# A change to a kernel

A Trainium2 kernel in raw Bass. Each change is traced through the code before it is run; then its result is given, and at the end why.

## The inputs

From the reference program:

~~~python
kernel_name = 'mk_audio_tower_d4_tok_audfeat512_r4_8f405a'
~~~

The reference program's inputs, by name, type and shape:

~~~text
x: float32 [64, 250, 24]
L0_tok_W: float32 [128, 120]
L0_tok_b: float32 [128]
L0_tok_gamma: float32 [128]
L0_tok_beta: float32 [128]
L0_attn_Lambda_re: float32 [128, 64]
L0_attn_Lambda_im: float32 [128, 64]
L0_attn_P: float32 [128, 64, 2]
L0_attn_B: float32 [128, 64, 2]
L0_attn_C: float32 [128, 64, 2]
L0_attn_D: float32 [128]
L0_attn_log_step: float32 [128]
L0_ffn_W_router: float32 [128, 32]
L0_ffn_b_router: float32 [32]
L0_ffn_W_up: float32 [8, 128, 341]
L0_ffn_b_up: float32 [8, 341]
L0_ffn_W_down: float32 [32, 341, 128]
L0_ffn_b_down: float32 [32, 128]
L1_attn_li_Win: float32 [128, 128]
L1_attn_li_Wrec: float32 [128, 128]
L1_attn_li_tau: float32 [128]
L1_attn_li_b: float32 [128]
L1_attn_li_Wout: float32 [128, 128]
L1_attn_re_Wq: float32 [128, 128]
L1_attn_re_Wk: float32 [128, 128]
L1_attn_re_Wv: float32 [128, 128]
L1_attn_re_Wo: float32 [128, 128]
L1_attn_re_bo: float32 [128]
L1_attn_re_theta: float32 [8]
L1_attn_re_gnw: float32 [128]
L1_attn_re_gnb: float32 [128]
L1_attn_la_Wq: float32 [128, 128]
L1_attn_la_bq: float32 [128]
L1_attn_la_Wk: float32 [128, 128]
L1_attn_la_bk: float32 [128]
L1_attn_la_Wv: float32 [128, 128]
L1_attn_la_bv: float32 [128]
L1_attn_la_Wo: float32 [128, 128]
L1_attn_la_bo: float32 [128]
L1_attn_rt_W1: float32 [32, 128]
L1_attn_rt_b1: float32 [32]
L1_attn_rt_W2: float32 [3, 32]
L1_attn_rt_b2: float32 [3]
L1_attn_fusion_w: float32 [3]
L1_attn_ln_w: float32 [128]
L1_attn_ln_b: float32 [128]
L1_ffn_gate_w: float32 [128, 16]
L1_ffn_w1: float32 [16, 128, 512]
L1_ffn_b1: float32 [16, 512]
L1_ffn_w2: float32 [16, 512, 128]
L1_ffn_b2: float32 [16, 128]
L1_ffn_sw1: float32 [128, 512]
L1_ffn_sb1: float32 [512]
L1_ffn_sw2: float32 [512, 128]
L1_ffn_sb2: float32 [128]
L2_attn_W_slow: float32 [2576, 128]
L2_attn_W_out: float32 [128, 512]
L2_attn_ln_gamma: float32 [128]
L2_attn_ln_beta: float32 [128]
L2_ffn_Wg: float32 [128, 8]
L2_ffn_W1: float32 [8, 128, 256]
L2_ffn_b1: float32 [8, 256]
L2_ffn_W2: float32 [8, 256, 128]
L2_ffn_b2: float32 [8, 128]
L3_attn_pos_emb: float32 [1, 511, 128]
L3_attn_Wq: float32 [128, 128]
L3_attn_bq: float32 [128]
L3_attn_Wk: float32 [128, 128]
L3_attn_bk: float32 [128]
L3_attn_Wv: float32 [128, 128]
L3_attn_bv: float32 [128]
L3_attn_Wp: float32 [128, 128]
L3_attn_bp: float32 [128]
L3_attn_Wo: float32 [128, 128]
L3_attn_bo: float32 [128]
L3_attn_pos_bias_u: float32 [8, 16]
L3_attn_pos_bias_v: float32 [8, 16]
L3_ffn_Wg: float32 [128, 16]
L3_ffn_bg: float32 [16]
L3_ffn_We: float32 [16, 128, 128]
L3_ffn_be: float32 [16, 128]
~~~

## The kernel

This version passes the check below. Parts that the changes do not touch are left out, as marked.

~~~python
import concourse.bass as bass
from concourse import mybir
from contextlib import ExitStack, contextmanager
F32 = mybir.dt.float32
BF16 = mybir.dt.bfloat16
I32 = mybir.dt.int32
U32 = mybir.dt.uint32
ALU = mybir.AluOpType
ACT = mybir.ActivationFunctionType
AX = mybir.AxisListType
B = 64
TIN = 250
# ... lines 13 to 26 left out
        self.eng, self.sem, self.n = eng, sem, 0
# ... lines 28 to 31 left out
class Stage:
# ... lines 33 to 43 left out
    def ps(self, name, shape, dt=F32):
        return self.ctx.enter_context(self.nc.psum_tensor(f"{self.name}_{name}", shape, dt))
    def sem(self, name):
        s = self.ctx.enter_context(self.nc.semaphore(f"{self.name}_{name}"))
        self.sems.append(s)
        return s
# ... lines 50 to 72 left out
def consts_stage(nc, st, ident):
    ready = st.sem("ident_ready")
    with st.step() as block:
        @block.gpsimd
        def _(pool):
            nc.gpsimd.memset(ident[:], 0.0).then_inc(ready, 1)
# ... lines 79 to 82 left out
def tok_stage(nc, c, x, W, b, gamma, beta, H):
    K = CTX * DIN
    NG, NB = NT // CT, 3
    with Stage(nc, "tok") as st:
# ... lines 87 to 93 left out
        acc = st.ps("acc", [D, 4 * D])
# ... lines 95 to 99 left out
        s_in = [st.sem(f"loaded{i}") for i in range(NB)]
        s_tp = st.sem("transposed")
        s_cp = st.sem("copied")
        s_mm = st.sem("multiplied")
        s_h = st.sem("h_ready")
        s_own = st.sem("own")
# ... lines 106 to 111 left out
        V = nc.vector
        with st.step() as block:
            @block.sync
            def _(sp):
                sp.dma_start(wn[:], W[:, :]).then_inc(s_w, 16)
# ... lines 117 to 129 left out
            def _(pe):
                pe.wait_ge(s_w, 64)
                nc.tensor.transpose(tp[0][:, 0, :], wn[:], c.ident[:]).then_inc(s_tp, 1)
# ... lines 133 to 222 left out
def ln_stage(nc, c, name, src, dst, dstT, second=None):
    NG, NB = NT // CT, 5
    with Stage(nc, name) as st:
# ... lines 226 to 233 left out
        s_in = [st.sem(f"loaded{q}") for q in range(NB)]
# ... lines 235 to 237 left out
        s_own = st.sem("own")
        s_x = st.sem("x_ready")
        s_tp = st.sem("transposed")
        s_cp = st.sem("xT_ready")
# ... lines 242 to 247 left out
        V = nc.vector
# ... lines 249 to 261 left out
        with st.step() as block:
# ... lines 263 to 337 left out
            def _(act):
                def roots(q):
                    k = q % NB
                    act.wait_ge(s_mv[k], q // NB + 1)
                    nc.scalar.activation(rstd[k][:], mv[k][:, :, 1], ACT.Sqrt, bias=epsc[:, 0:1]).then_inc(s_sq, 1)
                def roots_z(q):
                    k = q % NB
                    act.wait_ge(s_vz, q + 1)
                    nc.scalar.activation(rstd[k][:], mv[k][:, :, 1], ACT.Sqrt, bias=epsc[:, 0:1]).then_inc(s_qz, 1)
                def turned(q):
                    for g in range(2):
                        act.wait_ge(s_tp, 2 * q + g + 1)
                        nc.scalar.activation(xT[q % NB][:, 4 * g:4 * g + 4, :], tp[2 * (q % 2) + g][:, :, 0:HT], ACT.Copy).then_inc(s_cp, 1)
# ... lines 351 to 374 left out
SC = 8
# ... lines 376 to 388 left out
def s4_kernel_stage(nc, c, Lre, Lim, P, Bm, C, Dv, log_step, cos, sin, dre, dim, kpad):
    with Stage(nc, "s4k") as st:
# ... lines 391 to 411 left out
        s_in = st.sem("loaded")
        s_own = st.sem("own")
# ... lines 414 to 419 left out
        with st.step() as block:
# ... lines 421 to 436 left out
            def _(act):
                act.wait_ge(s_in, 16 * 15)
                nc.scalar.activation(ls[:], ls[:], ACT.Exp, scale=-1.0).then_inc(s_act, 1)
# ... lines 440 to 472 left out
            def _(pe):
                pe.wait_ge(s_q, 1)
                for k in range(11):
                    nc.tensor.transpose(tps[k // 4][:, k % 4, :], q[:, k, :, :].rearrange("p a n -> p (a n)"),
                                        c.ident[:]).then_inc(s_tp, 1)
        with nc.Fori(0, SN // SC) as i, st.step() as block:
            full = [D, SC, T]
            @block.vector
            def _(dve):
# ... lines 482 to 496 left out
                for k in range(2):
                    dve.wait_ge(s_mm, SC * 2 * (k + 1))
# ... lines 499 to 508 left out
        with st.step() as block:
            @block.vector
            def _(dve):
# ... lines 512 to 516 left out
                W = [x[:] for x in w]
# ... lines 518 to 540 left out
                V.tensor_tensor(W[6], s(1), W[6], ALU.subtract).then_inc(s_r, 1)
# ... lines 542 to 555 left out
def s4_conv_stage(nc, c, kpad, H, h_out, xn, xnT):
    NG, NB = NT // CT, 3
    with Stage(nc, "s4c") as st:
        U = st.sb("U", [HT, B, 2, D])
# ... lines 560 to 569 left out
        s_own = st.sem("own")
# ... lines 571 to 577 left out
        V = nc.vector
# ... lines 579 to 592 left out
        with st.step() as block:
# ... lines 594 to 630 left out
            def _(act):
                def roots(q):
                    act.wait_ge(s_mv, q + 1)
                    nc.scalar.activation(rstd[q % 2][:], mv[q % 2][:, :, 1], ACT.Sqrt, bias=epsc[:, 0:1]).then_inc(s_sq, 1)
                roots(0)
                for q in range(NG):
                    if q + 1 < NG:
                        roots(q + 1)
                    for g in range(2):
                        act.wait_ge(s_fl, 2 * q + g + 1)
                        nc.scalar.activation(Uf[:, CT * q + 4 * g:CT * q + 4 * g + 4, :], fl[2 * (q % 2) + g][:], ACT.Copy).then_inc(s_fc, 1)
# ... lines 642 to 662 left out
    with Stage(nc, "lnf") as st:
# ... lines 664 to 672 left out
        s_own = st.sem("own")
# ... lines 674 to 677 left out
        s_cp = st.sem("xT_ready")
        s_fr = st.sem("slot_free")
        V = nc.vector
        tiles = lambda t, q: t.rearrange("(j p) d -> p j d", p=HT)[:, CT * q:CT * q + CT, :]
        with st.step() as block:
# ... lines 683 to 722 left out
            def _(act):
                def roots(q):
                    act.wait_ge(s_mv, q + 1)
                    nc.scalar.activation(rstd[q % 2][:], mv[q % 2][:, :, 1], ACT.Sqrt, bias=epsc[:, 0:1]).then_inc(s_sq, 1)
                def turned(q):
                    for g in range(2):
                        act.wait_ge(s_tp, 2 * q + g + 1)
                        nc.scalar.activation(xT[q % NB][:, 4 * g:4 * g + 4, :], tp[2 * (q % 2) + g][:, :, 0:HT], ACT.Copy).then_inc(s_cp, 1)
# ... lines 731 to 746 left out
def route_stage(nc, c, name, E, cap, xnT, Wr, br, xp, idx_out, cum, ends):
# ... lines 748 to 754 left out
    with Stage(nc, name) as st:
# ... lines 756 to 762 left out
        bias = st.sb("bias", [HT, E])
# ... lines 764 to 766 left out
        before = st.sb("before", [128, 128])
# ... lines 768 to 783 left out
        cp = st.ps("cp", [128, 4])
        s_xt = [st.sem(f"chunk_loaded{q}") for q in range(NB)]
        s_in = st.sem("loaded")
        s_own = st.sem("own")
# ... lines 788 to 790 left out
        s_mx = st.sem("max_taken")
# ... lines 792 to 799 left out
        s_cp = st.sem("summed")
# ... lines 801 to 809 left out
        V = nc.vector
        grp = lambda m: m[:].rearrange("p (e c) -> p e c", c=C)
        with st.step() as block:
            @block.sync
            def _(sp):
                sp.dma_start(wr[:], Wr[:, :]).then_inc(s_in, 16)
                if br is not None:
                    sp.dma_start(bias[:], wide(br, HT)).then_inc(s_in, 16)
# ... lines 818 to 860 left out
            def _(dve):
# ... lines 862 to 867 left out
                for q in range(NQ):
                    cc, i0 = divmod(CT * q, TC)
                    dve.wait_ge(s_lp, q + 1)
                    V.tensor_tensor(L[:, i0:i0 + CT, :, cc], lp[q % 2][:], bias[:, None, :].to_broadcast([HT, CT, E]), ALU.add).then_inc(s_l, 1)
# ... lines 872 to 875 left out
                V.tensor_tensor(by_tile, by_tile, rb(0), ALU.subtract).then_inc(s_mx, 1)
# ... lines 877 to 886 left out
            def _(act):
                act.wait_ge(s_mx, 1)
                nc.scalar.activation(L[:], L[:], ACT.Exp).then_inc(s_ex, 1)
                act.wait_ge(s_pr, 1)
                for k in range(0, TC // 4, 2):
                    act.wait_ge(s_tp, k + 1)
                    nc.scalar.activation(PT[:, 4 * k * HT:4 * (k + 1) * HT].rearrange("p (a t) -> p a t", a=4), tp[k % 4][:, :, 0:HT],
                                         ACT.Copy).then_inc(s_pa, 1)
                nc.scalar.activation(Lg[:].rearrange("p (c i) e -> p i e c", c=C), L[:], ACT.Copy).then_inc(s_lg, 1)
        with st.step() as block:
# ... lines 897 to 937 left out
            def _(pe):
                for n in range(30):
                    pe.wait_ge(s_cnt, n + 1)
                    nc.tensor.matmul(cp[:, n % 2:n % 2 + 1], same[:], cnt[:, 0:1], start=True, stop=True).then_inc(s_cp, 1)
                pe.wait_ge(s_cnt, 31)
                nc.tensor.matmul(cp[:, 2:3], same[:], cnt[:, 0:1], start=True, stop=True).then_inc(s_cp, 1)
                nc.tensor.matmul(cp[:, 3:4], before[:], cnt[:, 1:2], start=True, stop=True).then_inc(s_cp, 1)
                pe.wait_ge(s_cnt, 32)
                nc.tensor.matmul(cp[:, 0:1], before[:], take[:], start=True, stop=True).then_inc(s_cp, 1)
# ... lines 947 to 967 left out
def experts_stage(nc, c, name, E, cap, F, share, fn, xp, idx_in, Wup, bup, Wdn, bdn, acc):
# ... lines 969 to 974 left out
    with Stage(nc, name) as st:
# ... lines 976 to 989 left out
        s_in = st.sem("loaded")
# ... lines 991 to 999 left out
        V = nc.vector
# ... lines 1001 to 1009 left out
        with nc.Fori(0, E // share) as i, st.step() as block:
# ... lines 1011 to 1056 left out
            def _(act):
                act.wait_ge(s_in, loads)
                for k in range(JOBS):
                    for f in range(FC):
# ... lines 1061 to 1063 left out
                        nc.scalar.activation(a[k % 2][0:fw[f], f, :], hp[f % 2][0:fw[f], :], fn,
                                             bias=bu[0:fw[f], f:f + 1]).then_inc(s_a, 1)
            @block.tensor
            def _(pe):
                def turn(k):
# ... lines 1069 to 1071 left out
                    for t in range(4):
                        nc.tensor.transpose(tp[:, t, 0:HT], xg[:, k, t, 0:D], c.ident[0:HT, 0:HT]).then_inc(s_tp, 1)
# ... lines 1074 to 1094 left out
def shared_stage(nc, c, xnT, sw1, sb1, sw2, sb2, h, h_out, F=512):
# ... lines 1096 to 1098 left out
    with Stage(nc, "shared") as st:
# ... lines 1100 to 1110 left out
        s_in = [st.sem(f"h_loaded{i}") for i in range(NB)]
# ... lines 1112 to 1126 left out
        with st.step() as block:
# ... lines 1128 to 1169 left out
            def _(act):
                for k in range(2 * NG):
                    if k >= 2:
                        act.wait_ge(s_dn, k - 1)
                    for f in range(FC):
                        act.wait_ge(s_up, k * FC + f + 1)
                        nc.scalar.activation(a[k % 2][:, f, :], hp[f][:], ACT.Gelu_apprx_tanh, bias=bu[:, f:f + 1]).then_inc(s_a, 1)
# ... lines 1177 to 1192 left out
NH = 8
# ... lines 1194 to 1196 left out
def turn_weights_stage(nc, c, name, weights, dst):
    n = len(weights)
    with Stage(nc, name) as st:
# ... lines 1200 to 1202 left out
        s_in = st.sem("loaded")
        s_tp = st.sem("transposed")
        s_cp = st.sem("copied")
        s_out = st.sem("stored")
        with st.step() as block:
# ... lines 1208 to 1215 left out
            def _(pe):
                pe.wait_ge(s_in, 16 * n)
                for k in range(n):
                    if k >= 2:
                        pe.wait_ge(s_cp, k - 1)
                    nc.tensor.transpose(tp[k % 2][:, 0, :], w[:, k, :], c.ident[:]).then_inc(s_tp, 1)
# ... lines 1222 to 1226 left out
def liquid_stage(nc, c, xnT, wt, li_tau, li_b, liqT):
    with Stage(nc, "liquid") as st:
# ... lines 1229 to 1239 left out
        s_in = st.sem("loaded")
        s_own = st.sem("own")
        s_mm = st.sem("multiplied")
        s_cp = st.sem("copied")
# ... lines 1244 to 1247 left out
        V = nc.vector
# ... lines 1249 to 1278 left out
        with st.step() as block:
            @block.scalar
            def _(act):
                nc.scalar.activation(ab[:], S[:], ACT.Abs).then_inc(s_act, 1)
                act.wait_ge(s_p, 1)
                nc.scalar.activation(t1[:], t1[:], ACT.Exp).then_inc(s_act, 1)
                act.wait_ge(s_act, 2)
                nc.scalar.activation(t1[:], t1[:], ACT.Ln, bias=1.0).then_inc(s_act, 1)
# ... lines 1287 to 1299 left out
        with nc.Fori(0, T // US) as i, st.step() as block:
# ... lines 1301 to 1311 left out
            def _(act):
                for k in range(US):
# ... lines 1314 to 1316 left out
                    nc.scalar.activation(a[k % 2][:], pp[k % 2][:, 0:B], ACT.Tanh, bias=cols[:, 1:2]).then_inc(s_act, 1)
# ... lines 1318 to 1338 left out
def mix_weights_stage(nc, c, xnT, W1, b1, W2, b2, fusion, wgt):
    R = D // 4
    with Stage(nc, "mixw") as st:
# ... lines 1342 to 1353 left out
        s_in = st.sem("loaded")
        s_own = st.sem("own")
# ... lines 1356 to 1359 left out
        V = nc.vector
        with st.step() as block:
# ... lines 1362 to 1375 left out
            def _(pe):
                pe.wait_ge(s_in, 16 * 13)
                nc.tensor.transpose(p[0][:, 0:R], w1[:], c.ident[0:R, 0:R]).then_inc(s_mm, 1)
                nc.tensor.transpose(p[1][0:R, 0:3], w2[:], c.ident[0:3, 0:3]).then_inc(s_mm, 1)
# ... lines 1380 to 1405 left out
            def _(act):
                act.wait_ge(s_x, 5)
                nc.scalar.activation(z[:], z[:], ACT.Exp).then_inc(s_act, 1)
def head_masks(pool, nc, own, headmask, blockmask=None):
# ... lines 1410 to 1413 left out
        own(P.affine_select(out=v, in_=v, compare_op=ALU.is_ge, fill=0.0, base=0, pattern=[[-HD, NH], [0, wd]], channel_multiplier=1))
        own(P.affine_select(out=v, in_=v, compare_op=ALU.is_ge, fill=0.0, base=HD - 1, pattern=[[HD, NH], [0, wd]], channel_multiplier=-1))
PARTS = (slice(0, 112), slice(112, HT))
def retention_stage(nc, c, xnT, liqT, wt, vecs, theta, wgt, h, h_out):
# ... lines 1418 to 1420 left out
    with Stage(nc, "ret") as st:
# ... lines 1422 to 1455 left out
        mx = [st.sb(f"mx{k}", [HT, 2, NH]) for k in range(2)]
# ... lines 1457 to 1470 left out
        s_own = st.sem("own")
# ... lines 1472 to 1478 left out
        s_mx = st.sem("max_ready")
# ... lines 1480 to 1494 left out
        V, P = nc.vector, nc.gpsimd
        tmp_ = lambda k: sc[k % 2][1][:, 0:2, :]
        with st.step() as block:
# ... lines 1498 to 1524 left out
            def _(dve):
# ... lines 1526 to 1535 left out
                V.tensor_scalar(diff[:], diff[:], 0.0, None, ALU.max).then_inc(s_mx, 1)
# ... lines 1537 to 1548 left out
            def _(act):
                act.wait_ge(s_mx, 1)
                for k in range(NH):
                    if k >= 2:
                        act.wait_ge(s_gr, k - 1)
                    nc.scalar.activation(tmp_(k), diff[:], ACT.Exp, scale=th[:, k:k + 1]).then_inc(s_da, 1)
# ... lines 1555 to 1567 left out
        with nc.Fori(0, B // G) as i, st.step() as block:
# ... lines 1569 to 1584 left out
            def _(pe):
# ... lines 1586 to 1652 left out
                def turn_out(j):
                    p = free("X", j)
                    pe.wait_ge(s_dd, dve_upto("N", j))
                    for f in range(2):
                        nc.tensor.transpose(p[:, 1, f * HT:(f + 1) * HT], lin[:, f, :], c.ident[0:HT, 0:HT])
                    pe.wait_ge(s_gr, j + 1)
                    for f in range(2):
                        ins = nc.tensor.transpose(p[:, 0, f * HT:(f + 1) * HT], co[:, f].rearrange("p h d -> p (h d)"), c.ident[0:HT, 0:HT])
                    ins.then_inc(s_g, 1)
                def outs(j):
                    p = free("O", j)
                    pe.wait_ge(s_li, j + 1)
                    pe.wait_ge(s_da, act_upto("X", j))
# ... lines 1666 to 1692 left out
            def _(dve):
# ... lines 1694 to 1725 left out
                def maxed(j, f):
                    m = mx[j % 2][:, f, :]
                    own(V.tensor_reduce(m, sc[j % 2][f][:], AX.X, ALU.max))
                    V.tensor_scalar(m, m, -1.0, None, ALU.mult).then_inc(s_mx, 1)
# ... lines 1730 to 1743 left out
                def centred(j):
# ... lines 1745 to 1747 left out
                    own(V.tensor_reduce(mu[:], pv[:, :, :, 0:HD], AX.X, ALU.add))
# ... lines 1749 to 1752 left out
                def varied(j):
                    dve.wait_ge(s_sq, j + 1)
                    own(V.tensor_reduce(gm[:], sq[:], AX.X, ALU.add))
# ... lines 1756 to 1838 left out
            def _(act):
                def exped(j, f):
                    act.wait_ge(s_mx, 2 * j + f + 1)
                    for hd in range(NH):
                        sv = sc[j % 2][f][:, hd, :]
                        ins = nc.scalar.activation(sv, sv, ACT.Exp, bias=mx[j % 2][:, f, hd:hd + 1])
                    ins.then_inc(s_ex, 1)
                def elu_parts(j):
# ... lines 1847 to 1850 left out
                    nc.scalar.activation(Eq[:], p[:, 0, 0:T], ACT.Exp, bias=cols[:, 0:1])
                    nc.scalar.activation(Rq[:], p[:, 0, 0:T], ACT.Relu, bias=cols[:, 0:1]).then_inc(s_da, 1)
                    act.wait_ge(s_dd, dve_upto("V", j))
                    nc.scalar.activation(Ek[:], zk[:, 0], ACT.Exp).then_inc(s_el, 1)
                    nc.scalar.activation(Rk[:], zk[:, 0], ACT.Relu).then_inc(s_el, 1)
                def turned(j, q):
# ... lines 1857 to 1863 left out
                    nc.scalar.activation(dst, src, ACT.Copy).then_inc(s_da, 1)
# ... lines 1865 to 1867 left out
                def roots(j):
                    if j >= 2:
# ... lines 1870 to 1872 left out
                        nc.scalar.activation(sd[:], mv[j % 2][:, :, 1], ACT.Sqrt, bias=eps[:, 0:1]).then_inc(s_ls, 1)
# ... lines 1874 to 1876 left out
                def turned_out(j):
                    p = slot("X", j)
                    act.wait_ge(s_g, at["X", j] + 1)
                    for k in range(2):
                        ins = nc.scalar.activation(oT[:, k].rearrange("p f t -> p (f t)"), p[:, k, 0:T], ACT.Copy, scale=mw[:, j, 1 + k:2 + k])
# ... lines 1882 to 1899 left out
FH = 8
FD = 64
SL = B
PROJ = FH * (5 * FD + 2)
KW = FH * FD
def slow_weights_stage(nc, c, W, dst, Wout, dst_out):
    NR = 5 * KW // 128
    with Stage(nc, "slow") as st:
# ... lines 1908 to 1911 left out
        tp = [st.ps(f"tp{i}", [D, 4, 128]) for i in range(2)]
        s_in = st.sem("loaded")
        s_tp = st.sem("transposed")
        s_cp = st.sem("copied")
        s_out = st.sem("stored")
        HR = 5 * FD + 2
        src_kind = [0, 1, 3, 2, 4]
        with st.step() as block:
            @block.sync
            def _(sp):
                for n in range(NR):
                    kind, hp = divmod(n, 4)
                    for a in range(2):
                        r = (2 * hp + a) * HR + src_kind[kind] * FD
                        sp.dma_start(w[a * FD:(a + 1) * FD, n, :], W[r:r + FD, :]).then_inc(s_in, 16)
                for hd in range(FH):
                    r = hd * HR + 5 * FD
                    sp.dma_start(w[2 * hd:2 * hd + 2, NR, :], W[r:r + 2, :]).then_inc(s_in, 16)
# ... lines 1930 to 1936 left out
            def _(pe):
                pe.wait_ge(s_in, 16 * (2 * NR + FH + 1))
                for n in range(NR + 5):
                    if n >= 2:
                        pe.wait_ge(s_cp, n - 1)
                    if n < NR:
                        ins = nc.tensor.transpose(tp[n % 2][:, 0, :], w[:, n, :], c.ident[:])
                    elif n == NR:
                        ins = nc.tensor.transpose(tp[n % 2][:, 0, 0:2 * FH], w[0:2 * FH, n, :], c.ident[0:2 * FH, 0:2 * FH])
                    else:
                        ins = nc.tensor.transpose(tp[n % 2][:, 0, :], wo[:, n - NR - 1, :], c.ident[:])
# ... lines 1948 to 1959 left out
def delta_stage(nc, c, xT, wslow, kr, ur, zz):
    with Stage(nc, "delta") as st:
        X = st.sb("X", [D, SL, T])
        W = st.sb("W", [D, PROJ])
        xc = st.sb("xc", [D, 2, SL])
        QK = st.sb("QK", [128, 5, KW])
        sb_ = st.sb("sb", [128, FH, 2])
        mx = st.sb("mx", [128, 3 * FH])
# ... lines 1968 to 1972 left out
        half_mask = [st.sb(f"hm{what}", [128, FD]) for what in "ULZ"]
        lvl = [(st.sb(f"B{k}{g}{p}", [128, 4, 2, FD]), st.sb(f"U{k}{g}{p}", [128, 4, FD]))
# ... lines 1975 to 1977 left out
        P = [st.sb(f"P{k}", [128, 4, FD]) for k in range(2)]
        az = [st.sb(f"az{g}", [128, 4, FD]) for g in range(2)]
        Uf = st.sb("Uf", [128, 4, 2, FD])
        Z = st.sb("Z", [128, 4, 2, FD])
        gp = [st.ps(f"gp{i}", [128, 512]) for i in range(2)]
        pR = [[st.ps(f"pR{k}{p}", [128, 8, FD]) for p in range(2)] for k in range(2)]
        pS = [st.ps(f"pS{k}", [128, 4, 2, FD]) for k in range(2)]
        s_w = st.sem("weights")
        s_own = st.sem("own")
# ... lines 1987 to 1991 left out
        s_mx = st.sem("max_ready")
# ... lines 1993 to 2004 left out
        V = nc.vector
# ... lines 2006 to 2018 left out
        def step_of(new, old, done):
            with st.step() as block:
                solve, prep = old is not None, new is not None
                @block.tensor
                def _(pe):
# ... lines 2024 to 2031 left out
                    kt = lambda kind, hd: KT[FD * (hd % 2):FD * (hd % 2) + FD, 4 * kind + hd // 2, :]
                    for n, (g, l, k) in enumerate(slots):
# ... lines 2034 to 2060 left out
                        if n in PROJ_AT:
                            j = PROJ_AT[n]
                            free(j)
                            if j == 0:
                                pe.wait_ge(s_x, 1)
                                mm(gp[0][:, 0:2 * FH], xv, W[:, 5 * KW:PROJ]).then_inc(s_g, 1)
                            else:
                                mm(gp[j % 2][:], xv, W[:, (j - 1) * KW:j * KW]).then_inc(s_g, 1)
                        if n in TURN_AT:
# ... lines 2070 to 2073 left out
                            for m in range(4):
                                ins = nc.tensor.transpose(gp[j % 2][:, m * 128:(m + 1) * 128],
                                                          QK[:, j, m * 128:(m + 1) * 128], c.ident[:])
                            ins.then_inc(s_g, 1)
                        if n in GRAM_AT:
# ... lines 2079 to 2083 left out
                            for a in range(4):
                                hd = 2 * a + g
                                for h in HALF:
                                    ins = mm(gp[(9 + j) % 2][h, a * FD:(a + 1) * FD], kt((1, 2, 1)[kind], hd)[:, h], kt((1, 2, 0)[kind], hd)[:, h])
                            ins.then_inc(s_g, 1)
                @block.scalar
                def _(act):
                    for n, (g, l, k) in enumerate(slots):
                        if solve and l < SQ:
                            act.wait_ge(s_S[k], SQ * g + l + 1)
                            m = 2 if l < SQ - 1 else 1
                            nc.scalar.activation(later(k, l + 1)[0][:, :, 0:m, :], pS[k][:, :, 0:m, :], ACT.Copy).then_inc(s_ac[k], 1)
                        if not prep:
                            continue
                        if n in PROJ_READ:
# ... lines 2099 to 2103 left out
                            else:
                                nc.scalar.activation(QK[:, j - 1, :], gp[j % 2][:], ACT.Copy).then_inc(s_e, 1)
                            if j == 5:
                                nc.scalar.activation(sb_[:], sb_[:], ACT.Sqrt).then_inc(s_be, 1)
                        if n == EXP_AT:
                            act.wait_ge(s_sh, 1)
                            nc.scalar.activation(QK[:, 0:3, :], QK[:, 0:3, :], ACT.Exp).then_inc(s_ex, 1)
                        if n in TURN_READ:
                            j = TURN_READ[n]
                            act.wait_ge(s_g, 7 + j)
                            nc.scalar.activation(KT[:, 4 * j:4 * j + 4, :], gp[j % 2][:].rearrange("p (a s) -> p a s", a=4),
                                                 ACT.Copy).then_inc(s_e, 1)
                qk = QK[:, 0:3, :].rearrange("p k (h d) -> p (k h) d", d=FD)
                wide_of = lambda t: t[:].unsqueeze(2).to_broadcast([128, 3 * FH, FD])
                @block.gpsimd
                def _(pool):
                    if not prep:
                        return
                    pool.wait_ge(s_mx, 1)
                    nc.gpsimd.tensor_tensor(qk, qk, wide_of(mx), ALU.subtract).then_inc(s_sh, 1)
# ... lines 2124 to 2126 left out
                def _(dve):
                    own = Chain(dve, s_own)
                    if prep:
                        V.tensor_copy(xc[:].rearrange("p a s -> p s a"), X[:, :, bass.ds(2 * new, 2)]).then_inc(s_x, 1)
                    for n, (g, l, k) in enumerate(slots):
# ... lines 2132 to 2147 left out
                        if n == MAX_AT:
                            dve.wait_ge(s_e, 4)
                            V.tensor_reduce(mx[:], qk, AX.X, ALU.max).then_inc(s_mx, 1)
                        if n in VAL_AT:
# ... lines 2152 to 2156 left out
                            V.tensor_tensor(first(vk, vg)[1][:], vv, be.to_broadcast([128, 4, FD]),
                                            ALU.mult).then_inc(s_v, 1)
                        if n == SUM_AT:
                            dve.wait_ge(s_ex, 1)
                            own(V.tensor_reduce(sm[:], qk, AX.X, ALU.add))
# ... lines 2162 to 2168 left out
                        if n in MASK_AT:
# ... lines 2170 to 2172 left out
                            G = gp[(9 + j) % 2][:, 0:4 * FD].rearrange("p (a s) -> p a s", a=4)
                            bc = lambda m: half_mask[m][:, None, :].to_broadcast([128, 4, FD])
# ... lines 2175 to 2197 left out
        with st.step() as block:
            @block.sync
            def _(sp):
                xv = xT.rearrange("p (b t) -> p b t", b=B)
                for k in range(8):
                    sp.dma_start(X[:, 8 * k:8 * k + 8, :], xv[:, 8 * k:8 * k + 8, :]).then_inc(s_w, 16)
                sp.dma_start(W[:], wslow[:, :]).then_inc(s_w, 16)
# ... lines 2205 to 2210 left out
                own(nc.gpsimd.memset(maskZ[64:128, 0:64], 0.0))
                own(nc.gpsimd.affine_select(out=maskU[:], in_=maskZ[:], compare_op=ALU.is_gt, fill=0.0, base=0,
                                            pattern=[[1, 128]], channel_multiplier=-1))
                own(nc.gpsimd.affine_select(out=maskL[:], in_=maskZ[:], compare_op=ALU.is_gt, fill=0.0, base=0,
                                            pattern=[[-1, 128]], channel_multiplier=1))
                own(nc.gpsimd.affine_select(out=maskZ[:], in_=maskZ[:], compare_op=ALU.is_ge, fill=0.0, base=0,
                                            pattern=[[1, 128]], channel_multiplier=-1))
                for m, full in enumerate((maskU, maskL, maskZ)):
                    for h in HALF:
                        own(nc.gpsimd.tensor_copy(half_mask[m][h, :], full[h, h]))
        NP = T // 2
        step_of(0, None, None)
        step_of(1, 0, None)
        with nc.Fori(0, NP - 2) as i:
            step_of(i + 2, i + 1, i)
        step_of(None, NP - 1, NP - 2)
        step_of(None, None, NP - 1)
def recur_stage(nc, c, kr, ur, zz, hs):
    SC = 16
    NL = SL // SC
    GROUPS = ((0, 62), (62, 61))
    TG = 62
    CP = 2 * TG
    WQ = 16 * 34
    with Stage(nc, "recur") as st:
        K = [st.sb(f"K{a}", [CP, SL, FD]) for a in range(2)]
        U = [st.sb(f"U{a}", [128, TG, FD]) for a in range(2)]
        Hh = [st.sb(f"H{a}", [CP, SL, FD]) for a in range(2)]
        pr = [st.sb(f"pr{a}", [CP, SL, FD]) for a in range(2)]
        W = [st.sb(f"W{a}", [128, 4 * WQ]) for a in range(2)]
        par = st.sb("par", [128, 2])
        e = [st.sb(f"e{a}", [CP, FD]) for a in range(2)]
        w = [st.sb(f"w{a}", [CP, SL, 2]) for a in range(2)]
        dot = [st.sb(f"dot{a}", [CP, SL]) for a in range(2)]
        mx = [st.sb(f"mx{a}", [CP, 1]) for a in range(2)]
# ... lines 2246 to 2252 stand in the diff
        s_tr = [st.sem(f"turned{a}") for a in range(2)]
        s_dg = [st.sem(f"spread{a}") for a in range(2)]
# ... lines 2255 to 2260 stand in the diff
            @block.vector
            def _(dve):
                for a in range(2):
                    V.memset(W[a][:], 0.0).then_inc(s_own[0], 1)
                V.tensor_reduce(par[:], c.ident[:].rearrange("p (s h) -> p h s", h=2), AX.X, ALU.add).then_inc(s_own[0], 1)
                dve.wait_ge(s_own[0], 3)
        with nc.Fori(0, FH // 2) as i, nc.Fori(0, 2) as half, st.step() as block:
            @block.sync
            def _(sp):
                chains = lambda t, a: t[i, bass.ds(half * HT + GROUPS[a][0], GROUPS[a][1])].rearrange("t h s d -> (t h) s d")
                for k in range(NL):
                    r = slice(k * SC, (k + 1) * SC)
                    for a, (t0, tg) in enumerate(GROUPS):
                        for p in (slice(0, 112), slice(112, 2 * tg)):
                            sp.dma_start(K[a][p, r, :], chains(kr, a)[p, r, :]).then_inc(s_in[k], 16)
                            sp.dma_start(Hh[a][p, r, :], chains(zz, a)[p, r, :]).then_inc(s_in[k], 16)
                        sp.dma_start(U[a][2 * SC * k:2 * SC * (k + 1), 0:tg, :],
                                     ur[i].rearrange("s h t d -> (s h) t d")[2 * SC * k:2 * SC * (k + 1), bass.ds(half * HT + t0, tg), :]).then_inc(s_in[k], 16)
# ... lines 2279 to 2285 stand in the diff
                sp.wait_ge(s_out, 64 * NL)
            @block.scalar
            def _(act):
                def spread(a, t):
                    n, tg = t + 1, GROUPS[a][1]
                    act.wait_ge(s_tr[a], n)
                    nc.scalar.activation(W[a][0:2 * n, 0:34 * TG].rearrange("p (m x) -> p m x", x=34)[:, 0:tg, 0:2],
                                         wT[a][0:2 * n, 0:2 * tg].rearrange("p (m h) -> p m h", h=2), ACT.Copy).then_inc(s_dg[a], 1)
# ... lines 2294 to 2326 stand in the diff
                own = [Chain(dve, s_own[a]) for a in range(2)]
                def dots(a, t):
                    n, cp = t + 1, 2 * GROUPS[a][1]
                    if t:
                        dve.wait_ge(s_ex[a], t)
                    V.tensor_tensor(pr[a][0:cp, 0:n, :], K[a][0:cp, 0:n, :], e[a][0:cp, None, :].to_broadcast([cp, n, FD]), ALU.mult).then_inc(s_own[a], 1)
                    if t:
                        V.reciprocal(ri[a][0:cp], rs[a][0:cp]).then_inc(s_own[a], 1)
                    own[a].n += 2 if t else 1
                    dve.wait_ge(s_own[a], own[a].n)
                    own[a](V.tensor_reduce(dot[a][0:cp, 0:n], pr[a][0:cp, 0:n, :], AX.X, ALU.add))
                    both = [cp, n, 2]
                    V.scalar_tensor_tensor(w[a][0:cp, 0:n, :], dot[a][0:cp, 0:n].unsqueeze(2).to_broadcast(both), ri[a][0:cp, 0:1],
                                           par[0:cp, None, :].to_broadcast(both), ALU.mult, ALU.mult).then_inc(s_dot[a], 1)
# ... lines 2341 to 2348 stand in the diff
                for t in range(SL):
                    if t % SC == 0:
                        dve.wait_ge(s_in[t // SC], 160)
                    dots(0, t)
                    if t:
                        finish(1, t - 1)
                    dots(1, t)
                    finish(0, t)
                finish(1, SL - 1)
def delta_out_stage(nc, c, hs, wout, xn, h, h_out):
    NG, NB = B // 2, 3
    EDGE = (slice(0, 112), slice(112, HT))
    with Stage(nc, "dout") as st:
        wo = st.sb("wo", [128, 4, D])
        t = [st.sb(f"t{q}", [HT, 4, KW]) for q in range(NB)]
        tT = [st.sb(f"tT{q}", [128, 4, HT]) for q in range(2)]
        hb = [st.sb(f"hb{q}", [HT, 4, D]) for q in range(NB)]
        xb = [st.sb(f"xb{q}", [HT, 4, D]) for q in range(NB)]
        tp = [st.ps(f"tp{i}", [128, 4, 128]) for i in range(4)]
        yp = [st.ps(f"yp{i}", [HT, 4, D]) for i in range(2)]
        s_w = st.sem("weights")
        s_in = [st.sem(f"loaded{q}") for q in range(NB)]
        s_h = [st.sem(f"h_loaded{q}") for q in range(NB)]
        s_out = [st.sem(f"stored{q}") for q in range(NB)]
        s_tp = st.sem("transposed")
        s_cp = st.sem("copied")
        s_mm = st.sem("multiplied")
        s_hx = st.sem("input_added")
        s_y = st.sem("y_ready")
        with st.step() as block:
            @block.sync
            def _(sp):
                sp.dma_start(wo[:], wout[:, :, :]).then_inc(s_w, 16)
                sp.wait_ge(s_w, 16)
        tiles = lambda x, g: x.rearrange("(j p) d -> p j d", p=HT)[:, 4 * g:4 * g + 4, :]
        states = hs.rearrange("f s (c p) h d -> f p (s c) (h d)", c=2)
        with st.step() as block:
# ... lines 2386 to 2407 left out
            def _(pe):
                def turn(n):
# ... lines 2410 to 2414 left out
                    for m in range(4):
                        ins = nc.tensor.transpose(tp[j][:, m, 0:HT], t[g % NB][:, j, m * 128:(m + 1) * 128], c.ident[0:HT, 0:HT])
# ... lines 2417 to 2432 left out
            def _(act):
                for n in range(4 * NG):
# ... lines 2435 to 2437 left out
                    nc.scalar.activation(tT[n % 2][:], tp[n % 4][:, :, 0:HT], ACT.Copy).then_inc(s_cp, 1)
# ... lines 2439 to 2455 left out
def choice_stage(nc, c, xn, xnT, Wg, W1, b1, W2, b2, h, h_out):
    with Stage(nc, "choice") as st:
# ... lines 2458 to 2484 left out
        gp = [st.ps(f"gp{i}", [128, 512]) for i in range(2)]
        tp = [st.ps(f"tp{i}", [128, 4, 128]) for i in range(2)]
        up = [st.ps(f"up{i}", [128, 2, 2, CS]) for i in range(2)]
        s_in = st.sem("loaded")
        s_xt = [st.sem(f"chunk_loaded{q}") for q in range(NQ)]
        s_own = st.sem("own")
# ... lines 2491 to 2503 left out
        V = nc.vector
# ... lines 2505 to 2548 left out
        with st.step() as block:
            @block.vector
            def _(dve):
# ... lines 2552 to 2554 left out
                own(V.tensor_reduce(red[:, 0, :], Lf, AX.X, ALU.max))
                V.tensor_tensor(Lf, Lf, rb(0), ALU.subtract).then_inc(s_x, 1)
                dve.wait_ge(s_act, 1)
                own(V.tensor_reduce(red[:, 1, :], Lf, AX.X, ALU.add))
# ... lines 2559 to 2566 left out
            def _(act):
                act.wait_ge(s_x, 1)
                nc.scalar.activation(L[:], L[:], ACT.Exp).then_inc(s_act, 1)
            @block.tensor
            def _(pe):
                pe.wait_ge(s_x, 2)
                for r in range(RG):
                    for k in range(2):
                        m = 2 * r + k
                        nc.tensor.transpose(tp[m // 4][:, m % 4, 0:HT], L[:, k, 16 * r:16 * r + 16, :].rearrange("p b e -> p (b e)"), c.ident[0:HT, 0:HT]).then_inc(s_mm, 1)
        full = [128, RG, T]
        with nc.Fori(0, 30) as i, st.step() as block:
            @block.vector
            def _(dve):
# ... lines 2581 to 2584 left out
                own(V.tensor_reduce(cnt[:], t1[:], AX.X, ALU.add))
                own(V.scalar_tensor_tensor(cand[:], cnt[:], float(CK), cand[:], ALU.is_ge, ALU.mult))
                own(V.tensor_tensor(tau[:], tau[:], cand[:], ALU.max))
        with st.step() as block:
            @block.vector
            def _(dve):
# ... lines 2591 to 2594 left out
                own(V.tensor_reduce(cnt[:], t1[:], AX.X, ALU.add))
# ... lines 2596 to 2612 left out
            def _(pe):
                pe.wait_ge(s_x, 1)
                for m in range(8):
                    r, cc = divmod(m, 2)
                    nc.tensor.transpose(tp[m // 4][0:HT, m % 4, :], PT[:, r, cc * HT:(cc + 1) * HT], c.ident[:]).then_inc(s_mm, 1)
        xv, hv, ov = tiles_of(xn), tiles_of(h), tiles_of(h_out)
        with nc.Fori(0, B // 2) as i, st.step() as block:
# ... lines 2620 to 2639 left out
            def _(pe):
# ... lines 2641 to 2647 left out
                for k in range(2):
                    for cc in range(2):
                        if k:
                            pe.wait_ge(s_pt, cc + 1)
                        for m in range(4):
                            pe.wait_ge(s_po, 2 * k + cc + 1)
                            ins = nc.tensor.transpose(tp[cc][:, m, 0:HT], PG[k][:, cc, 2 * m:2 * m + 2, :].rearrange("p e s -> p (e s)"),
                                                      c.ident[0:HT, 0:HT])
# ... lines 2656 to 2698 left out
            def _(act):
                for k in range(2):
                    for cc in range(2):
                        act.wait_ge(s_tp, 2 * k + cc + 1)
                        nc.scalar.activation(PGT[k][:, cc], tp[cc][:, :, 0:HT], ACT.Copy).then_inc(s_pt, 1)
                for e in range(CE):
                    act.wait_ge(s_up, e + 1)
                    for f in range(2):
                        nc.scalar.activation(a[:, e, f].rearrange("p b s -> p (b s)"), up[e % 2][:, f].rearrange("p b s -> p (b s)"),
                                             ACT.Gelu, bias=bu[:, e, f:f + 1]).then_inc(s_a, 1)
RP = 2 * T - 1
WB = T + HT - 1
def position_stage(nc, c, pos, Wp, bp, pT):
    with Stage(nc, "pos") as st:
# ... lines 2713 to 2717 left out
        tp = st.ps("tp", [D, 4, 128])
        op = st.ps("op", [D, 4 * HT])
        s_in = st.sem("loaded")
# ... lines 2721 to 2723 left out
        with st.step() as block:
# ... lines 2725 to 2733 left out
            def _(pe):
                pe.wait_ge(s_in, 48)
                for k in range(4):
                    ins = nc.tensor.transpose(tp[:, k, 0:HT], e[:, k, :], c.ident[0:HT, 0:HT])
# ... lines 2738 to 2747 left out
def relative_stage(nc, c, xnT, pT, Wq, bq, Wk, bk, Wv, bv, Wo, bo, pu, pv_, scr, h, h_out):
# ... lines 2749 to 2753 left out
    with Stage(nc, "rel") as st:
# ... lines 2755 to 2772 left out
        mx = [st.sb(f"mx{k}", [HT, 2, NH]) for k in range(2)]
        rc = st.sb("rc", [D, T])
        oT = st.sb("oT", [D, T])
        ring = [st.ps(f"ring{k}", [128, 2, 512]) for k in range(4)]
        s_w = st.sem("weights")
        s_own = st.sem("own")
# ... lines 2779 to 2788 left out
        s_mx = st.sem("max_ready")
# ... lines 2790 to 2792 left out
        V = nc.vector
        with st.step() as block:
# ... lines 2795 to 2815 left out
            def _(dve):
# ... lines 2817 to 2821 left out
                own(V.tensor_reduce(hp[:], hm[:].rearrange("p (r a) -> p a r", a=2), AX.X, ALU.add))
# ... lines 2823 to 2830 left out
        def step_of(new, cur):
# ... lines 2832 to 2850 left out
            with st.step() as block:
# ... lines 2852 to 2887 left out
                def _(pe):
# ... lines 2889 to 2933 left out
                    def turn(j, q):
# ... lines 2935 to 2937 left out
                        for sh in range(2):
                            for a in range(4):
                                ins = nc.tensor.transpose(p[0:HT, sh, a * 128:a * 128 + HT],
                                                          sc[j % NR][:, f, 4 * rp + a, sh * HT:(sh + 1) * HT], c.ident[0:HT, 0:HT])
# ... lines 2942 to 2983 left out
                def _(dve):
# ... lines 2985 to 2999 left out
                            V.tensor_tensor(Vp[j % 2][:], slot("V", j)[0:HT, 0, 0:2 * D].rearrange("p (f d) -> p f d", f=2).unsqueeze(2).to_broadcast(four),
                                            mk[:, None, :, :].to_broadcast(four), ALU.mult).then_inc(s_dd, 1)
                    def scored(j, q):
# ... lines 3003 to 3010 left out
                        if f:
                            own(V.tensor_reduce(mx[j % 2][:, f, hs_], rows_, AX.X, ALU.max))
                            V.tensor_scalar(mx[j % 2][:, f, hs_], mx[j % 2][:, f, hs_], -SCALE, None, ALU.mult).then_inc(s_mx, 1)
                        else:
                            own(V.tensor_reduce(mx[j % 2][:, f, hs_], rows_, AX.X, ALU.max))
                            V.tensor_tensor(rows_, rows_, mx[j % 2][:, f, hs_].unsqueeze(2).to_broadcast([HT, 4, T]), ALU.subtract).then_inc(s_mx, 1)
# ... lines 3017 to 3046 left out
                def _(act):
                    def exped(j, q):
                        f, rp = divmod(q, 2)
                        act.wait_ge(s_mx, 4 * j + q + 1)
# ... lines 3051 to 3058 left out
                    def kept(j, q):
# ... lines 3060 to 3063 left out
                        nc.scalar.activation(BD[j % 2][f][:, 4 * rp:4 * rp + 4, :].rearrange("p (b a) s -> p a b s", a=2)[:, par],
                                             slot("B", j, q)[0:HT, :, 0:WB], ACT.Copy).then_inc(s_da, 1)
                    def turned(j, q):
                        f, rp = divmod(q, 2)
                        act.wait_ge(s_g, at["T", j, q] + 1)
                        nc.scalar.activation(PT[:, :, 4 * rp:4 * rp + 4, f * HT:(f + 1) * HT],
                                             slot("T", j, q)[0:HT].rearrange("p s (a t) -> p s a t", a=4)[:, :, :, 0:HT], ACT.Copy).then_inc(s_da, 1)
# ... lines 3071 to 3083 left out
def last_stage(nc, c, Wg, bg, We, be, h, out):
    E = 16
# ... lines 3086 to 3088 left out
    with Stage(nc, "last") as st:
        H = st.sb("H", [HT, NT, D])
# ... lines 3091 to 3114 left out
        s_in = [st.sem(f"loaded{k}") for k in range(NG)]
        s_own = st.sem("own")
# ... lines 3117 to 3121 left out
        s_cp = st.sem("xT_ready")
# ... lines 3123 to 3130 left out
        V = nc.vector
        tiles = lambda t, q: t.rearrange("(j p) d -> p j d", p=HT)[:, CT * q:CT * q + CT, :]
        with st.step() as block:
# ... lines 3134 to 3150 left out
            def _(pe):
# ... lines 3152 to 3165 left out
                nc.tensor.transpose(p[2][0:E, 0:B], hot[:], c.ident[0:B, 0:B]).then_inc(s_mm, 1)
            @block.scalar
            def _(act):
                def roots(q):
                    act.wait_ge(s_mv, q + 1)
                    nc.scalar.activation(rstd[q % 2][:], mv[q % 2][:, :, 1], ACT.Sqrt, bias=epsc[:, 0:1]).then_inc(s_sq, 1)
                def turned(q):
                    for g in range(2):
                        act.wait_ge(s_tp, 2 * q + g + 1)
                        nc.scalar.activation(xa[:, 4 * q + 2 * g:4 * q + 2 * g + 2, :].rearrange("p b (c t) -> p (b c) t", c=2),
                                             tp[2 * (q % 2) + g][:, :, 0:HT], ACT.Copy).then_inc(s_cp, 1)
# ... lines 3177 to 3183 left out
                nc.scalar.activation(z[:], z[:], ACT.Exp).then_inc(s_act, 1)
# ... lines 3185 to 3282 left out
def build_audio_tower(nc, a, out):
# ... lines 3284 to 3295 left out
    with Stage(nc, "const") as st:
        class c:
            ident = st.sb("ident", [128, 128])
# ... lines 3299 to 3301 left out
        with Stage(nc, "front") as st:
            H = st.sb("H", [HT, NT, D])
# ... lines 3304 to 3358 left out
~~~

## The check

Each version is built for the chip and then run in the instruction-level simulator with its race detector on. The run must end, and the outputs must be finite and agree with the reference within bounds. A version can fail by a data race, a semaphore race, a deadlock, NaN or inf, wrong values, a read of memory that it has not written, or a refusal by the build. The simulator fills memory that was never written with NaN and refuses most reads of bytes that still belong to an earlier tile.

## Change 1, to the kernel above

~~~diff
--- before.py
+++ after.py
@@ -2246,7 +2246,7 @@
         rs = [st.sb(f"rs{a}", [CP, 1]) for a in range(2)]
         ri = [st.sb(f"ri{a}", [CP, 1]) for a in range(2)]
         wT = [st.ps(f"wT{a}", [128, 512]) for a in range(2)]
-        acc = [st.ps(f"acc{a}", [128, 512]) for a in range(2)]
+        acc = [[st.ps(f"acc{a}{q}", [128, 512]) for q in range(2)] for a in range(2)]
         s_in = [st.sem(f"loaded{k}") for k in range(NL)]
         s_own = [st.sem(f"own{a}") for a in range(2)]
         s_dot = [st.sem(f"dots{a}") for a in range(2)]
@@ -2255,6 +2255,7 @@
         s_sum = [st.sem(f"summed{a}") for a in range(2)]
         s_mx = [st.sem(f"max{a}") for a in range(2)]
         s_ex = [st.sem(f"exp{a}") for a in range(2)]
+        s_cp = [st.sem(f"kept{a}") for a in range(2)]
         s_out = st.sem("stored")
         V = nc.vector
         with st.step() as block:
@@ -2279,7 +2280,7 @@
                 for k in range(NL):
                     r = slice(k * SC, (k + 1) * SC)
                     for a, (t0, tg) in enumerate(GROUPS):
-                        sp.wait_ge(s_mx[a], (k + 1) * SC)
+                        sp.wait_ge(s_cp[a], (k + 1) * SC)
                         for p in (slice(0, 112), slice(112, 2 * tg)):
                             sp.dma_start(hs[i].rearrange("s t h d -> (t h) s d")[bass.ds(half * (2 * HT) + 2 * t0 + p.start, p.stop - p.start), r, :],
                                          Hh[a][p, r, :]).then_inc(s_out, 16)
@@ -2294,33 +2295,43 @@
                 def exped(a, t):
                     cp = 2 * GROUPS[a][1]
                     act.wait_ge(s_mx[a], t + 1)
-                    nc.scalar.activation(e[a][0:cp], Hh[a][0:cp, t, :], ACT.Exp, bias=mx[a][0:cp, 0:1],
+                    nc.scalar.activation(e[a][0:cp], acc[a][t % 2][0:cp, 0:FD], ACT.Exp, bias=mx[a][0:cp, 0:1],
                                          accum_out=rs[a][0:cp, 0:1]).then_inc(s_ex[a], 1)
+                def keep(a, t):
+                    cp = 2 * GROUPS[a][1]
+                    act.wait_ge(s_mx[a], t + 1)
+                    nc.scalar.activation(Hh[a][0:cp, t, :], acc[a][t % 2][0:cp, 0:FD], ACT.Copy).then_inc(s_cp[a], 1)
                 for t in range(SL):
                     spread(0, t)
                     if t:
                         exped(1, t - 1)
+                        keep(1, t - 1)
                     spread(1, t)
                     if t + 1 < SL:
                         exped(0, t)
+                    keep(0, t)
+                keep(1, SL - 1)
             @block.tensor
             def _(pe):
                 for t in range(SL):
                     n = t + 1
                     for a, (t0, tg) in enumerate(GROUPS):
                         cp = 2 * tg
+                        if t % SC == 0:
+                            pe.wait_ge(s_in[t // SC], 160)
+                        if t >= 2:
+                            pe.wait_ge(s_cp[a], t - 1)
+                        nc.tensor.matmul(acc[a][t % 2][0:cp, 0:FD], c.ident[0:cp, 0:cp], Hh[a][0:cp, t, :], start=True, stop=False)
                         pe.wait_ge(s_dot[a], n)
                         nc.tensor.transpose(wT[a][0:2 * n, 0:cp], w[a][0:cp, 0:n, :].rearrange("p s h -> p (s h)"),
                                             c.ident[0:cp, 0:cp]).then_inc(s_tr[a], 1)
-                        if t % SC == 0:
-                            pe.wait_ge(s_in[t // SC], 160)
                         pe.wait_ge(s_dg[a], n)
                         for j in range(16):
                             for q in range(4):
                                 m = 16 * q + j
                                 if m < tg:
-                                    ins = nc.tensor.matmul(acc[a][32 * q:32 * q + 32, 0:FD], W[a][0:2 * n, WQ * q + 32 * j:WQ * q + 32 * j + 32],
-                                                           U[a][0:2 * n, m, :], start=(j == 0), stop=(j == 15 or m + 1 == tg))
+                                    ins = nc.tensor.matmul(acc[a][t % 2][32 * q:32 * q + 32, 0:FD], W[a][0:2 * n, WQ * q + 32 * j:WQ * q + 32 * j + 32],
+                                                           U[a][0:2 * n, m, :], start=False, stop=(j == 15 or m + 1 == tg))
                         ins.then_inc(s_sum[a], 1)
             @block.vector
             def _(dve):
@@ -2341,8 +2352,7 @@
                 def finish(a, t):
                     cp = 2 * GROUPS[a][1]
                     dve.wait_ge(s_sum[a], t + 1)
-                    own[a](V.tensor_tensor(Hh[a][0:cp, t, :], acc[a][0:cp, 0:FD], Hh[a][0:cp, t, :], ALU.add))
-                    V.tensor_reduce(mx[a][0:cp], Hh[a][0:cp, t, :], AX.X, ALU.max, negate=True).then_inc(s_mx[a], 1)
+                    V.tensor_reduce(mx[a][0:cp], acc[a][t % 2][0:cp, 0:FD], AX.X, ALU.max, negate=True).then_inc(s_mx[a], 1)
                 for a in range(2):
                     own[a](V.memset(e[a][:], 1.0))
                     own[a](V.memset(ri[a][:], 1.0 / FD))
~~~

### Trace

**1. Hunks in order.**
- `acc` becomes four PSUM tensors, `acc{a}{q}`, each [128, 512] F32.
- New semaphores `s_cp[a]`, named `kept{a}`.
- The stores on sync wait on `s_cp[a]` instead of `s_mx[a]`.
- Scalar: `exped` reads `acc[a][t % 2]`. New `keep(a, t)` copies that PSUM slice to `Hh[a][0:cp, t, :]`.
- Tensor: the `s_in` wait moves up, a wait on `s_cp[a]` is added, and an identity matmul seeds the bank with `Hh[a][0:cp, t, :]`. The quadrant matmuls all become `start=False`.
- Vector: `finish` loses its add and its `own[a]` call. The max reduce reads PSUM.

**2. Space.** [128, 512] F32 is 2 KiB per partition, one bank. `wT` takes 2 and `acc` takes 4, so the stage holds 6 of 8 banks. The names acc00, acc01, acc10 and acc11 differ. What the enclosing stages hold in PSUM is left out, but the delta stage opens gp 2 + pR 4 + pS 2 = 8 banks in the same kernel. If it runs under the same outer stage, nothing outer holds a bank. Two semaphores are added.

**3. Seed operands.** The stationary operand is `c.ident[0:cp, 0:cp]` and the moving operand is `Hh[a][0:cp, t, :]`. Both are F32 in SBUF from partition 0, with K = cp = 124 or 122. The output is cp partitions by 64 columns in one bank. Identity transposed times the data gives the data, and the shapes agree.

**4. Is `Hh[a][t]` loaded before the seed?** Per k, the loads for each a are two partition slices times K and Hh (4), plus one U. Two groups make 10 DMAs, or 160. At t=0, 16, 32 and 48 the tensor queue runs `pe.wait_ge(s_in[t // SC], 160)` before the seed. Only the full sum reaches 160, so row t has landed. For t=17 the wait at 16 already covers it.

**5. Written bits.** Could a `start=False` matmul overwrite the seed or add to an old value?
- The seed's `start=True` clears the whole 2 KiB bank over every quadrant it writes. The Trainium skill's PSUM page rounds M up to 32, so M=124 or 122 gives partitions 0 to 127. It then sets the bits on columns 0 to 63.
- Every quadrant matmul of that t targets those columns and therefore adds. No further start falls in this bank before t+2. `wT[a]`, whose transpose comes between, is another bank.
- The result is zz plus the products, the same sum as the old `tensor_tensor`.

**6. Partitions beyond cp.** The q=3 matmuls write 96:128, while the seed names data only up to 123 or 121. The same page says the unnamed partitions of a written quadrant get their bit set while their data stays untouched. Rows 124..127 (122..127 for a=1) may then add zero to stale or NaN bytes. Does anything read them?
- `exped`, `keep` and the reduce all slice `0:cp`.
- PSUM is written per partition, and the extra rows never feed `Hh`, `mx` or `e`.
- Numerically this is harmless. What remains is whether the simulator objects to adding onto unwritten PSUM in unread rows. The printed code does not settle that.

**7. Products land correctly.** For m=16q+j, the spread puts two values at 34m = 544q+34j. The window starts at 544q+32j, so they sit at offset 2j, output partition 32q+2j+h = 2m+h. For a=0, m=62 and 63 are skipped; for a=1, m=61 is skipped too. `ins` is still the last matmul issued. The stop flag has no effect on the bits.

**8. Reuse of `acc[a][t % 2]`.**
- t=0 and t=1 use slots not yet used in this trip of the `nc.Fori` loops.
- At t=2 the wait is `s_cp[a] >= 1`, meaning `keep(a,0)` has completed. At t=33 it is 32, from `keep(a,31)`. At t=63 it is 62, from `keep(a,61)`.
- On scalar, `exped(a,·)` precedes `keep(a,·)` for the same step, and that queue is strict FIFO. Both readers are finished.
- The vector reduce of t-2 precedes both through `s_mx`.

So the seed overlaps no reader in its bank.

**9. Bank collisions between readers.** The reduce waits on `s_sum[a] >= t+1`, incremented by the last matmul, and matmuls complete in program order. `exped` and `keep` wait on `s_mx[a] >= t+1`, incremented by the reduce. The reduce of t comes after `keep(a,t-1)`, since its matmuls wait for `spread(a,t)`, which scalar issues after `keep(a,t-1)`; their indices also differ in parity and so do their banks. The seed for t+1 is likewise in the other bank.

**10. `keep` writes `Hh[a][t]` after the seed read it.** The chain is seed, quadrant matmuls in order, `s_sum`, reduce, `s_mx`, `keep`. It closes. Stores of rows 16k..16k+15 wait on `s_cp[a] >= 16(k+1)`, met after `keep(a,16k+15)`. The last needs 64, and there are 64 keeps per a: for a=1, t=0..62 in the loop plus `keep(1, SL - 1)`. `s_out` still counts 4 stores × 16 = 64 per k.

**11. Removed own link.** Each `own` call adds one to both count and semaphore, so dropping it keeps them equal. At t≥1, `dots` adds 2 to n for two increments. What else did that wait cover?
- `mx` overwritten at t: `dots(a,t)` has waited on `s_ex[a] >= t`, so `exped(a,t-1)` has read it.
- `ri` overwritten at t while `w` of t-1 used it: `finish(a,t-1)` waited on `s_sum[a] >= t`, which is past `s_dot`.
- `e` and `rs` rewritten by `exped(a,t)`: `s_mx` at t+1 comes after `dots(a,t)`'s waits.

**12. Deadlock.**
- PE at t, a=0 needs `keep(0,t-2)`, the end of scalar trip t-2. That needs `finish(0,t-2)`, whose matmuls have been issued.
- PE at t, a=1 needs `keep(1,t-2)` in scalar trip t-1, after `spread(0,t-1)` and `exped(1,t-2)`. These depend on PE work of t-1 at a=0 and on `finish(1,t-2)`, all earlier.
- Vector `dots(1,t)` needs `exped(1,t-1)`, which follows `spread(0,t)` and so transpose (0,t). That one needs `dots(0,t)` and `s_cp[0] >= t-1`, both available.

No cycle appears for t=0, 1, 2 or 63.

**13. Operand legality.** The vector reduce has one F32 PSUM input and an SBUF output. Scalar reads F32 PSUM and writes SBUF, with `accum_out` as before. The bias `mx` is still the negated maximum of the same values.

**14. Weighing.** No fault follows from the printed lines. The riskiest new access is the seed into a reused bank, closed by `pe.wait_ge(s_cp[a], t - 1)` together with `exped` preceding `keep`. The leftover doubt is the unread rows above cp in step 6. The forecast is a pass.

Verdict before the run: it passes the check (chance of passing: 77 in 100).

### Result

The version read memory that it had not written, or went out of bounds.

~~~text
RuntimeError: Attempt to read data for psum tensor recur_acc00 (id: 92) accessed memory that's potentially conflicting with
  - delta_pR00 (line 45, 
~~~

## Trying a fix

Step 6 found it: a `start=False` matmul at q=3 reads `recur_acc00` rows 124..127, which the seed's 124 rows never wrote, and `delta_pR00` last owned that bank. The message is cut after `line 45,`. Widening the seed to 128 rows also mends rows 122..127 for a=1.

~~~diff
--- before.py
+++ after.py
@@ -2322,5 +2322,5 @@
                         if t >= 2:
                             pe.wait_ge(s_cp[a], t - 1)
-                        nc.tensor.matmul(acc[a][t % 2][0:cp, 0:FD], c.ident[0:cp, 0:cp], Hh[a][0:cp, t, :], start=True, stop=False)
+                        nc.tensor.matmul(acc[a][t % 2][:, 0:FD], c.ident[0:cp, :], Hh[a][0:cp, t, :], start=True, stop=False)
                         pe.wait_ge(s_dot[a], n)
                         nc.tensor.transpose(wT[a][0:2 * n, 0:cp], w[a][0:cp, 0:n, :].rearrange("p s h -> p (s h)"),
~~~

The stationary operand becomes cp by 128; its columns from cp up are zero in those rows, so the seed writes zeros there and leaves rows 0 to cp-1 as before. Every row that q=3 adds to is then written. No bank, semaphore or count changes, and K still covers only loaded rows of `Hh`. The remaining risk is a fault in the moved waits that the first stop hid, though steps 8 to 12 recount cleanly. Chance of passing: 88 in 100.

The patched version passed the check.

The run confirms that the seed over all 128 partitions removes the refusal and that no second fault stood behind it; the patched version was not run on a chip. The patch cures the fault: real zeros reach the rows above cp before the products add to them. It adds no instruction or wait and gives up no part of the change. The one line covers both groups and both slots.

## Why change 1 failed

A matmul without `first_mm` adds to old data wherever the written bit is set, and the Trainium skill's PSUM page says that the bit covers a whole quadrant per column, so it is set even on rows that the seed did not write. The old kernel was protected by `start=(j == 0)`, which overwrote all 32 rows of each quadrant before anything was added.

On trn2, only the checker objects. The PSUM page says such rows accumulate onto stale data, but rows do not mix and every reader slices `0:cp`, so no result changes (not run on a chip).

The trace in hindsight. Step 6 found the exact place, then asked only whether anyone reads those rows afterwards, and called the question of the simulator unsettled. The accumulating matmul is itself the read. The stated check fails "a read of memory that it has not written" and says that the simulator "refuses most reads of bytes that still belong to an earlier tile", and it names no exemption for rows whose result is discarded.

Step 2 also had the delta stage filling all 8 banks, so old owners for these bytes were at hand, yet it was used only for the space sum. Step 5 declared the seeding equal to the old sum without limiting this to rows below cp. Step 14 ranked slot reuse as the riskiest access and left the open doubt as a footnote. The ordering steps 8 to 12 stand on a recount, and the patched version keeps those lines.

To carry over. When a seed matmul replaces `start=True` on the first product, compare the partitions that the seed names with those of every later accumulating output in that bank. Where the written bit is set on an extra row that such an output names, the matmul reads the old bytes. This checker refuses that if the tensor has not itself written them, even if the result is never used.
